# A change to a kernel

A Trainium2 kernel in raw Bass. Each change is traced through the code before it is run; then its result is given, and at the end why.

## The inputs

From the reference program:

~~~python
kernel_name = 'mk_flamingo_gated_d1_seqx_r8_024e00'
~~~

The reference program's inputs, by name, type and shape:

~~~text
x: float32 [32, 56, 128]
ctx_1024: float32 [32, 1500, 128]
g_xattn: float32 [1]
g_ffn: float32 [1]
L0_xattn_Wq: float32 [128, 1024]
L0_xattn_Wk: float32 [128, 1024]
L0_xattn_Wv: float32 [128, 1024]
L0_xattn_Wo: float32 [1024, 128]
L0_ffn_gamma1: float32 [128]
L0_ffn_Wq: float32 [128, 128]
L0_ffn_bq: float32 [128]
L0_ffn_Wdown: float32 [128, 64]
L0_ffn_bdown: float32 [64]
L0_ffn_Wup: float32 [64, 256]
L0_ffn_bup: float32 [256]
L0_ffn_Wo: float32 [128, 128]
L0_ffn_bo: float32 [128]
L0_ffn_gamma2: float32 [128]
L0_ffn_Wg: float32 [128, 8]
L0_ffn_bg: float32 [8]
L0_ffn_We: float32 [8, 128, 128]
~~~

## The kernel

This version passes the check below. Parts that the changes do not touch are left out, as marked.

~~~python
from contextlib import ExitStack
import numpy as np
import concourse.bass as bass
from concourse import mybir
ALU = mybir.AluOpType
ACT = mybir.ActivationFunctionType
AX = mybir.AxisListType
F32 = mybir.dt.float32
BF16 = mybir.dt.bfloat16
S = 56
D = 128
NP = 16
G = 64
TG = G + S
T = 2 * S
GT = 2 * T
DK = 64
C = 8
NT = 14
FH = 16
FD = 8
E = 8
# ... lines 23 to 26 left out
XB = 4
# ... lines 28 to 38 left out
TILE_AT = {first_step(f): f for f in range(NT)}
LAST_STEP = first_step(NT - 1) + 2
TAIL = 14
END = 16
# ... lines 43 to 50 stand in the diff
def bank_uses():
    uses, count, ys = {}, [0, 0], [0]
    def fill(name, b):
        count[b] += 1
        uses[name] = (b, count[b], ys[0] if b == 0 else 0)
    def fills(kind, g, which):
# ... lines 57 to 78 left out
USES = bank_uses()
def build(nc, xp, x_t, ctx_t, wq, wk, wv, wo, fw, fup, fdn, fwe, out):
    with ExitStack() as stack:
        def sb(name, shape, dt=F32):
            return stack.enter_context(nc.sbuf_tensor(name, shape, dt))
        def two(name, shape, dt=F32):
            return [sb(f"{name}_{i}", shape, dt) for i in range(2)]
        def sem(name):
            return stack.enter_context(nc.semaphore(name))
        ps_a = stack.enter_context(nc.psum_tensor("ps_a", [128, 2, 512], F32))
        ps_b = stack.enter_context(nc.psum_tensor("ps_b", [128, 2, 512], F32))
        ps_c = stack.enter_context(nc.psum_tensor("ps_c", [128, 2, 512], F32))
        ps_e = stack.enter_context(nc.psum_tensor("ps_e", [128, 2, 512], F32))
        ident = sb("ident", [128, 128])
# ... lines 93 to 113 left out
        bias = sb("bias", [128, 3 * D])
# ... lines 115 to 131 left out
        exb = [sb(f"exb_{i}", [128, E + 2, D]) for i in range(XB)]
# ... lines 133 to 139 left out
        fqkv = two("fqkv", [128, 3 * D])
        prod1 = sb("prod1", [128, FH, FH, FD])
        prod2 = sb("prod2", [128, FH, FD, FH])
        lmax = two("lmax", [128, FH])
        e_sb = two("e_sb", [128, FH, FH])
# ... lines 145 to 150 left out
        r2 = two("r2", [128, 1])
        x2T = two("x2T", [128, 128])
        glog = two("glog", [128, E])
        gmax = two("gmax", [128, 1])
        gexp = two("gexp", [128, E])
        gsum = two("gsum", [128, 1])
        ginv = two("ginv", [128, 1])
        gate = two("gate", [128, E])
        out_sb = two("out_sb", [128, D])
        loads = """wk0_in wk1_in wq0_in wq1_in cT0_in cT_in xT0_in xT_in xp0_in xp_in wv_in wo_in fw_in fup_in fdn_in fwe_in""".split()
        names = """consts mask_ready pads_zeroed
            wq_centred wqc_copied_act wqc_copied_dve up_made bias_copied w1_ready wx_made wx_ready wo_scaled
            bdb_ready experts_scaled g2_scaled gates_ready
            a0_full a1_full a0_free a1_free
            moments1 var1 rstd1_ready
            scores_made nmax_ready shifted probs_exp psum_ready prinv_ready norm_dve norm_pool
# ... lines 167 to 173 stand in the diff
        a_full = (s["a0_full"], s["a1_full"])
        stored = (s["stored0"], s["stored1"])
        a_free = (s["a0_free"], s["a1_free"])
        def score_banks(p):
# ... lines 178 to 183 stand in the diff
            sp.dma_start(wk_sb[:, 0:4, :], wk[:, 0:512].rearrange("d (c f) -> d c f", c=4)).then_inc(s["wk0_in"], 16)
            sp.dma_start(cT[:, 0:GT + G - S], ctx_t[:, 0:GT + G - S]).then_inc(s["cT0_in"], 16)
            sp.dma_start(wq_sb[:, 0:4, :], wq[:, 0:512].rearrange("d (c f) -> d c f", c=4)).then_inc(s["wq0_in"], 16)
            sp.dma_start(xp_sb[:, 0:2, :], xp[:, 0:2, :]).then_inc(s["xp0_in"], 16)
            sp.dma_start(wv_sb[:, :, :], wv.rearrange("d (r n) -> d r n", r=2)).then_inc(s["wv_in"], 16)
            sp.dma_start(xT[:, GT:], x_t[:, GT:]).then_inc(s["xT_in"], 16)
            sp.dma_start(cT[:, GT + G - S:], ctx_t[:, GT + G - S:]).then_inc(s["cT_in"], 16)
            sp.dma_start(wo_sb[:, :, :], wo.rearrange("(c p) f -> p c f", c=C)).then_inc(s["wo_in"], 16)
            sp.dma_start(fw_sb[:, :], fw).then_inc(s["fw_in"], 16)
            sp.dma_start(fup_sb[0:L + 1, :], fup).then_inc(s["fup_in"], 16)
            sp.dma_start(fdn_sb[0:L, :], fdn).then_inc(s["fdn_in"], 16)
            sp.dma_start(xp_sb[:, 2:NP, :], xp[:, 2:NP, :]).then_inc(s["xp_in"], 16)
            sp.dma_start(fwe_sb[:, :, :], fwe.rearrange("e d f -> d e f")).then_inc(s["fwe_in"], 16)
# ... lines 197 to 202 stand in the diff
            for b in range(2):
                sp.wait_ge(stored[b], 8 * NT)
        @block.gpsimd
        def _(pool):
            nc.gpsimd.memset(minus_half[:, :], -0.5)
            nc.gpsimd.memset(ident[:, :], 0.0).then_inc(s["consts"], 1)
            pool.wait_ge(s["consts"], 1)
            nc.gpsimd.affine_select(out=ident[:, :], in_=ident[:, :], compare_op=ALU.not_equal, fill=1.0,
# ... lines 211 to 213 left out
            nc.gpsimd.tensor_scalar(cmat[:, :], ident[:, :], 1.0 / D, 1.0, ALU.subtract, ALU.mult).then_inc(s["consts"], 1)
# ... lines 215 to 220 left out
            nc.gpsimd.tensor_copy(ident_b[:, :], ident[:, :]).then_inc(s["consts"], 1)
            pool.wait_ge(s["consts"], 7)
            nc.gpsimd.tensor_copy(hide_b[:, :, :], hide[:, :].unsqueeze(1).to_broadcast([128, C, S])).then_inc(s["mask_ready"], 1)
            def row_scales(lo, hi, n):
                pool.wait_ge(s["moments1"], hi)
                nc.gpsimd.tensor_scalar(ve1[:, lo:hi], mv1[:, lo:hi, 1], LN_EPS, float(DK), ALU.add, ALU.mult).then_inc(s["var1"], 1)
                pool.wait_ge(s["var1"], n)
                nc.gpsimd.tensor_tensor(rstd1[:, lo:hi], ve1[:, lo:hi], minus_half[:, lo:hi], ALU.pow).then_inc(s["rstd1_ready"], 1)
            def norm(p):
                pool.wait_ge(s["prinv_ready"], p + 1)
                pr = probs[p % 2]
                nc.gpsimd.tensor_tensor(pr[0:TG, NC:C, :, 0:S], pr[0:TG, NC:C, :, 0:S],
                                        prinv[p % 2][0:TG, NC:C, :].unsqueeze(3).to_broadcast([TG, C - NC, 2, S]),
                                        ALU.mult).then_inc(s["norm_pool"], 1)
            def products(f):
                pool.wait_ge(s["qkv_ready"], f + 1)
# ... lines 237 to 257 stand in the diff
                pool.wait_ge(s["hi_ready"], f + 1)
                nc.gpsimd.tensor_tensor(x[:, 0:5, :], x[:, 0:5, :], x[:, 5:10, :], ALU.add).then_inc(s["sum5"], 1)
                pool.wait_ge(s["sum5"], f + 1)
                nc.gpsimd.tensor_tensor(x[:, 0:2, :], x[:, 0:2, :], x[:, 2:4, :], ALU.add).then_inc(s["sum2"], 1)
                pool.wait_ge(s["sum2"], f + 1)
                nc.gpsimd.tensor_tensor(x[:, 0, :], x[:, 0, :], x[:, 1, :], ALU.add).then_inc(s["sum1"], 1)
                pool.wait_ge(s["sum1"], f + 1)
                if f >= 2:
                    pool.wait_ge(stored[f % 2], 16 * (f // 2))
                nc.gpsimd.tensor_tensor(out_sb[f % 2][:, :], x[:, 0, :], x[:, 4, :], ALU.add).then_inc(s["out_ready"], 1)
            def first_scale(f):
                pool.wait_ge(s["dvar_ready"], f + 1)
                nc.gpsimd.tensor_tensor(ve2[f % 2][:, :], eps2[:, :], dvar[f % 2][:, :].to_broadcast([128, 2]), ALU.add).then_inc(s["var2"], 1)
                pool.wait_ge(s["var2"], f + 1)
                nc.gpsimd.tensor_tensor(rstd2[f % XB][:, :], ve2[f % 2][:, :], minus_half[:, 0:2], ALU.pow).then_inc(s["rstd2_ready"], 1)
            def second_scale(f):
                pool.wait_ge(s["ssq_ready"], f + 1)
                nc.gpsimd.tensor_tensor(r2[f % 2][:, :], ssq[f % 2][:, :], minus_half[:, 0:1], ALU.pow).then_inc(s["r2_ready"], 1)
# ... lines 276 to 283 left out
                nc.gpsimd.tensor_tensor(x[:, E, :], x[:, E, :], x[:, E + 1, :], ALU.add).then_inc(s["last_base"], 1)
# ... lines 285 to 288 left out
            for t in range(2, TAIL):
                fa, fb, fc, fd = (TILE_AT.get(t - k) for k in range(4))
# ... lines 291 to 296 left out
                if fc is not None:
                    second_scale(fc)
                if fa is not None:
                    first_scale(fa)
                if fb is not None:
                    weighted(fb)
                if fc is not None:
                    gating(fc)
            for t in range(TAIL, END):
                fa, fb, fc, fd = (TILE_AT.get(t - k) for k in range(4))
                products(fb)
                outputs(fd)
                norm(t)
                second_scale(fc)
                first_scale(fa)
                weighted(fb)
# ... lines 313 to 331 stand in the diff
            act.dma_start(xT[:, 0:GT], x_t[:, 0:GT]).then_inc(s["xT0_in"], 16)
            act.dma_start(wq_sb[:, 4:8, :], wq[:, 512:1024].rearrange("d (c f) -> d c f", c=4)).then_inc(s["wq1_in"], 16)
            act.wait_ge(s["consts"], 1)
            nc.scalar.activation(junk[:, 0:1], minus_half[:, 0:1], ACT.Exp)
            def project(kind, g, k):
                b, n, _ = USES[kind, g, k]
# ... lines 338 to 341 left out
                nc.scalar.copy(dst[:, 2 * k:2 * k + 2, :],
                               ps_a[:, b, 0:2 * GT].rearrange("p (c t) -> p c t", c=2)).then_inc(a_free[b], 1)
            def values(p, bt):
                b, n, _ = USES["v", p, bt]
                act.wait_ge(a_full[b], n)
                nc.scalar.copy(v_sb[p % 2][:, bt, :, :], ps_a[:, b, :].rearrange("p (c d) -> p c d", c=C)).then_inc(a_free[b], 1)
# ... lines 348 to 352 left out
            def exps(p):
                act.wait_ge(s["shifted"], p + 1)
                act.wait_ge(s["rstd1_ready"], 1 if p < 2 else 2)
                nc.scalar.activation(probs[p % 2][0:TG, :, :, 0:S].rearrange("p c r k -> p r c k"),
                                     score_banks(p)[0:TG, :, 0:C * S].rearrange("p r (c k) -> p r c k", c=C), ACT.Exp,
                                     scale=rstd1[0:TG, p:p + 1]).then_inc(s["probs_exp"], 1)
            def turned_probs(p):
                for half, (made, ready) in enumerate((("p_lo", "pT_lo"), ("p_hi", "pT_hi"))):
                    act.wait_ge(s[made], p + 1)
                    nc.scalar.copy(
                        probsT[p % 2][:, half * 4:(half + 1) * 4, :].rearrange("p c (b q) -> p c b q", b=2),
                        score_banks(p)[:, half, :].rearrange("p (c b q) -> p c b q", c=4, b=2)[:, :, :, 0:S]).then_inc(s[ready], 1)
            def x1_copy(f):
                act.wait_ge(s["f1_made"], f + 1)
                if f >= XB:
                    act.wait_ge(s["out_ready"], f - XB + 1)
                x1 = ps_e[:, f % 2, 0:D]
                nc.scalar.activation(shade[:, :], x1, ACT.Copy, scale=-1.0 / D, accum_out=nmean[f % 2][:, :]).then_inc(s["nmean_ready"], 1)
                nc.scalar.copy(exb[f % XB][:, E + 1, :], x1).then_inc(s["x1_copied"], 1)
                act.wait_ge(s["nmean_ready"], f + 1)
                nc.scalar.activation(xc[f % XB][:, :], x1, ACT.Identity, bias=nmean[f % 2][:, :]).then_inc(s["centred"], 1)
                nc.scalar.activation(shade[:, :], x1, ACT.Square, bias=nmean[f % 2][:, :], accum_out=dvar[f % 2][:, :]).then_inc(s["dvar_ready"], 1)
            def kv_copy(f):
                act.wait_ge(s["qkv_ready"], f + 1)
                nc.scalar.copy(ps_e[:, f % 2, 2 * D:4 * D], fqkv[f % 2][:, D:3 * D]).then_inc(s["kv_copied"], 1)
            def head_exps(f):
                act.wait_ge(s["lshift_ready"], f + 1)
                nc.scalar.activation(e_sb[f % 2][:, :, :].rearrange("p h g -> p (h g)"), ps_e[:, f % 2, 0:2 * D], ACT.Exp,
                                     scale=float(FD) ** -0.5).then_inc(s["e_ready"], 1)
            def o_copy(f):
                act.wait_ge(s["o_turned"], f + 1)
                nc.scalar.copy(oT[f % 2][:, :], ps_c[:, 0, 0:128]).then_inc(s["oT_ready"], 1)
            def squares(f):
                if f == 0:
                    act.wait_ge(s["g2_scaled"], 1)
                act.wait_ge(s["x2_ready"], f + 1)
                nc.scalar.activation(junk[:, :], x2[f % 2][:, :], ACT.Square, accum_out=ssq[f % 2][:, :]).then_inc(s["ssq_ready"], 1)
                nc.scalar.activation(exb[f % XB][:, E, :], x2[f % 2][:, 0:D], ACT.Copy, scale=gates[:, 2:3]).then_inc(s["x2_scaled"], 1)
            def x2_copy(f):
                act.wait_ge(s["x2_turned"], f + 1)
# ... lines 393 to 399 stand in the diff
                act.wait_ge(s["hi_made" if half else "lo_made"], f + 1)
                for e in range(4 * half, 4 * half + 4):
# ... lines 402 to 407 stand in the diff
            nc.scalar.copy(wqc[:, 0:4, :], ps_e[:, 0, :].rearrange("p (c f) -> p c f", c=4)).then_inc(s["wqc_copied_act"], 1)
            for k in range(4):
                project("q", 0, k)
            values(0, 0)
            values(0, 1)
            exps(0)
            exps(1)
# ... lines 415 to 418 left out
            values(1, 0)
            values(1, 1)
            turned_probs(0)
            for k in range(4):
                project("k", 1, k)
            turned_probs(1)
# ... lines 425 to 428 left out
            for t in range(2, TAIL):
                fa, fb, fc = (TILE_AT.get(t - k) for k in range(3))
                if fc is not None:
                    o_copy(fc)
                if t < NP:
                    exps(t)
                for fill in PROJECT_AT.get(t, ()):
# ... lines 436 to 445 stand in the diff
                    values(t, 0)
                    values(t, 1)
                    turned_probs(t)
                if fc is not None:
                    gate_exps(fc)
# ... lines 451 to 499 stand in the diff
        def _(dve):
            for i in range(2):
                nc.vector.memset(probs[i][:, :, :, S:G], 0.0).then_inc(s["pads_zeroed"], 1)
# ... lines 503 to 505 left out
            def rows(lo, hi):
                for p in range(lo, hi):
                    ins = nc.vector.bn_stats(st1[:, p, :], xp_sb[:, p, :])
                return ins
# ... lines 510 to 516 left out
            def norm(p):
# ... lines 518 to 521 left out
                nc.vector.tensor_tensor(pr[0:TG, 0:NC, :, 0:S], pr[0:TG, 0:NC, :, 0:S],
                                        prinv[p % 2][0:TG, 0:NC, :].unsqueeze(3).to_broadcast([TG, NC, 2, S]),
                                        ALU.mult).then_inc(s["norm_dve"], 1)
            def new_x1(p):
                dve.wait_ge(s["y_made"], p + 1)
                nc.vector.scalar_tensor_tensor(out=x1T[:, p * T:(p + 1) * T], in0=ps_a[:, 0, 0:T], scalar=gates[:, 0:1],
                                               in1=xT[:, p * T:(p + 1) * T], op0=ALU.mult, op1=ALU.add).then_inc(s["x1T_ready"], 1)
            def scaled_qkv(f):
                dve.wait_ge(s["rstd2_ready"], f + 1)
                nc.vector.scalar_tensor_tensor(out=fqkv[f % 2][:, :], in0=ps_e[:, f % 2, D:4 * D], scalar=rstd2[f % XB][:, 1:2],
                                               in1=bias[:, :], op0=ALU.mult, op1=ALU.add).then_inc(s["qkv_ready"], 1)
# ... lines 533 to 545 stand in the diff
                nc.vector.tensor_reduce(ps_e[:, f % 2, 0:2 * D].rearrange("p (h g) -> p h g", h=FH), prod1[:, :, :, :],
                                        AX.X, ALU.add).then_inc(s["logit_ready"], 1)
            def shifted_logits(f):
                lg = ps_e[:, f % 2, 0:2 * D].rearrange("p (h g) -> p h g", h=FH)
# ... lines 550 to 552 left out
                nc.vector.tensor_tensor(lg, lg, lmax[f % 2][:, :].unsqueeze(2).to_broadcast([128, FH, FH]),
                                        ALU.subtract).then_inc(s["lshift_ready"], 1)
            def weighted(f):
# ... lines 556 to 568 stand in the diff
            def head_sums(f):
                dve.wait_ge(s["prod2_ready"], f + 1)
                dve.wait_ge(s["prod2_pool"], f + 1)
                nc.vector.tensor_reduce(ps_e[:, f % 2, 0:D].rearrange("p (h d) -> p h d", h=FH), prod2[:, :, :, :],
                                        AX.X, ALU.add).then_inc(s["oraw_ready"], 1)
            def normed_heads(f):
                dve.wait_ge(s["oraw_ready"], f + 1)
                dve.wait_ge(s["einv_ready"], f + 1)
                nc.vector.tensor_tensor(onorm[f % 2][:, :].rearrange("p (h d) -> p h d", h=FH), ps_e[:, f % 2, 0:D].rearrange("p (h d) -> p h d", h=FH),
                                        einv[f % 2][:, :].unsqueeze(2).to_broadcast([128, FH, FD]), ALU.mult).then_inc(s["onorm_ready"], 1)
            def new_x2(f):
                dve.wait_ge(s["o_made"], f + 1)
                nc.vector.scalar_tensor_tensor(out=x2[f % 2][:, 0:D], in0=xc[f % XB][:, :], scalar=rstd2[f % XB][:, 0:1], in1=ps_c[:, 1, 0:D],
                                               op0=ALU.mult, op1=ALU.add).then_inc(s["x2_ready"], 1)
            def gate_logits(f):
                dve.wait_ge(s["glog_made"], f + 1)
                dve.wait_ge(s["r2_ready"], f + 1)
                nc.vector.scalar_tensor_tensor(out=glog[f % 2][:, :], in0=ps_c[:, 1, 256:256 + E], scalar=r2[f % 2][:, :],
                                               in1=fw_sb[:, COL_BG:COL_BG + E], op0=ALU.mult, op1=ALU.add).then_inc(s["glog_ready"], 1)
                dve.wait_ge(s["glog_ready"], f + 1)
                nc.vector.tensor_reduce(gmax[f % 2][:, :], glog[f % 2][:, :], AX.X, ALU.max, negate=True).then_inc(s["gmax_ready"], 1)
            def gate_sum(f):
                dve.wait_ge(s["gexp_ready"], f + 1)
                nc.vector.reciprocal(ginv[f % 2][:, :], gsum[f % 2][:, :]).then_inc(s["ginv_ready"], 1)
# ... lines 593 to 599 stand in the diff
                dve.wait_ge(s["last_base"], 1)
                dve.wait_ge(s["gate_ready"], f + 1)
                dve.wait_ge(s["hi_made"], f + 1)
                for e in range(4, E):
                    if e > 4:
                        dve.wait_ge(s["last_acc"], e - 4)
                    nc.vector.scalar_tensor_tensor(out=x[:, E, :], in0=expert_banks(f)[:, 1, (e - 4) * D:(e - 3) * D], scalar=gate[f % 2][:, e:e + 1],
                                                   in1=x[:, E, :], op0=ALU.mult, op1=ALU.add).then_inc(s["last_acc"], 1)
            def last_sums(f):
                x = exb[f % XB]
                dve.wait_ge(s["lo_ready"], f + 1)
                nc.vector.tensor_tensor(x[:, 0:2, :], x[:, 0:2, :], x[:, 2:4, :], ALU.add).then_inc(s["last_half"], 1)
                dve.wait_ge(s["last_half"], 1)
                nc.vector.tensor_tensor(x[:, 0, :], x[:, 0, :], x[:, 1, :], ALU.add).then_inc(s["last_sum"], 1)
                dve.wait_ge(s["last_acc"], 4)
                dve.wait_ge(s["last_sum"], 1)
                dve.wait_ge(stored[f % 2], 16 * (f // 2))
                nc.vector.tensor_tensor(out_sb[f % 2][:, :], x[:, 0, :], x[:, E, :], ALU.add).then_inc(s["last_out"], 1)
# ... lines 618 to 620 left out
            for p in range(2):
                ins = nc.vector.bn_aggr(mv1[:, p, :], st1[:, p, :])
# ... lines 623 to 648 left out
            for p in range(2, NP):
                ins = nc.vector.bn_aggr(mv1[:, p, :], st1[:, p, :])
# ... lines 651 to 659 left out
            for t in range(2, TAIL):
                fa, fb, fc = (TILE_AT.get(t - k) for k in range(3))
                if t < NP:
                    score_max(t)
                if fb is not None:
                    products(fb)
                if t <= NP:
                    new_x1(t - 1)
                if fb is not None:
                    logits(fb)
                if fc is not None:
                    new_x2(fc)
# ... lines 672 to 674 left out
                if fb is not None:
                    shifted_logits(fb)
                if fc is not None:
# ... lines 678 to 729 stand in the diff
            last_gating(last)
            last_experts(last)
            last_sums(last)
        @block.tensor
        def _(pe):
            pe.wait_ge(s["consts"], 2)
            nc.tensor.matmul(ps_b[:, 0, :], ident[:, :], ident[:, :].unsqueeze(1).to_broadcast([128, 4, 128]), start=True, stop=True)
            def mm(o, lhsT, rhs, start=True, stop=True):
                return nc.tensor.matmul(o, lhsT, rhs, start=start, stop=stop, skip_group_check=True)
            def free_bank(b, n, ys):
                if n > 1:
                    pe.wait_ge(a_free[b], n - 1)
                if ys:
                    pe.wait_ge(s["x1T_ready"], ys)
            def project(kind, g, k):
# ... lines 745 to 747 left out
                for j in range(2):
                    ins = mm(ps_a[:, b, j * GT:(j + 1) * GT], w[:, 2 * k + j, :], src[:, g * GT:(g + 1) * GT])
                ins.then_inc(a_full[b], 1)
            def values(p, bt):
                b, n, ys = USES["v", p, bt]
                free_bank(b, n, ys)
                t0 = (2 * p + bt) * S
                for r in range(2):
                    ins = mm(ps_a[r * G:(r + 1) * G, b, :], cT[:, t0:t0 + G], wv_sb[:, r, :])
                ins.then_inc(a_full[b], 1)
            def scores(p):
# ... lines 759 to 767 left out
                for ch in range(C):
                    for bt, r in ((0, 0), (1, 1), (1, 0), (0, 1)):
                        t = slice(t0 + bt * S, t0 + (bt + 1) * S)
                        ins = mm(banks[bt * G:bt * G + S, r, ch * S:(ch + 1) * S], q[r * G:(r + 1) * G, ch, t],
                                 k[r * G:(r + 1) * G, ch, t], start=False, stop=False)
                ins.then_inc(s["scores_made"], 1)
            def shift(p):
                pe.wait_ge(s["nmax_ready"], p + 1)
                for r in range(2):
                    ins = mm(score_banks(p)[0:TG, r, 0:C * S], ident_b[0:TG, 0:TG],
                             nmax[p % 2][0:TG, r, :].unsqueeze(2).to_broadcast([TG, C, S]), start=False)
                ins.then_inc(s["shifted"], 1)
            def turn_probs(p):
                pe.wait_ge(s["norm_dve"], p + 1)
                pe.wait_ge(s["norm_pool"], p + 1)
                for ch in range(C):
                    ins = nc.tensor.transpose(score_banks(p)[:, ch // 4, ch % 4 * 128:ch % 4 * 128 + TG],
# ... lines 785 to 787 left out
            def attend(p):
# ... lines 789 to 794 left out
                for ch in range(4):
                    for bt in range(2):
                        for half, r in ((0, 0), (0, 1), (1, 1), (1, 0)):
                            c, j = 4 * half + ch, half ^ r
                            ins = mm(ps_a[j * G:(j + 1) * G, USES["o", p, half][0], ch * T + bt * S:ch * T + (bt + 1) * S],
# ... lines 800 to 802 left out
            def new_y(p):
# ... lines 804 to 807 left out
                for ch in range(C):
                    ins = mm(ps_a[:, 0, 0:T], wo_sb[:, ch, :], aT[p % 2][:, ch, :], start=(ch == 0), stop=(ch == C - 1))
# ... lines 810 to 817 left out
            def turn_o(f):
                pe.wait_ge(s["onorm_ready"], f + 1)
                if f > 0 and f - 1 in BIG:
                    pe.wait_ge(s["x2T_ready"], f)
                elif f > 0:
                    pe.wait_ge(s["lo_ready"], f)
                nc.tensor.transpose(ps_c[:, 0, 0:128], onorm[f % 2][:, :], ident[:, :]).then_inc(s["o_turned"], 1)
            def bias_o(f):
                if f > 0 and f - 1 in BIG:
                    pe.wait_ge(s["glog_ready"], f)
                elif f > 0:
                    pe.wait_ge(s["hi_ready"], f)
                else:
                    pe.wait_ge(s["wo_scaled"], 2)
                mm(ps_c[:, 1, 0:D], ident[:, :], fw_sb[:, COL_BO:COL_BO + D], stop=False)
            def new_o(f):
                pe.wait_ge(s["oT_ready"], f + 1)
                mm(ps_c[:, 1, 0:D], oT[f % 2][:, :], fw_sb[:, COL_WO:COL_WO + D], start=False).then_inc(s["o_made"], 1)
            def turn_x2(f):
                pe.wait_ge(s["x2_ready"], f + 1)
                nc.tensor.transpose(ps_c[:, 0, 128:256], x2[f % 2][:, 0:D], ident[:, :]).then_inc(s["x2_turned"], 1)
            def gate_logits(f):
                pe.wait_ge(s["x2T_ready"], f + 1)
                mm(ps_c[:, 1, 256:256 + E], x2T[f % 2][:, :], fwg_sb[:, :]).then_inc(s["glog_made"], 1)
            def expert_half(f, n):
                if f not in BIG:
                    pe.wait_ge(s["glog_ready"], f + 1)
                elif BIG[f] == "a":
# ... lines 846 to 851 stand in the diff
                    pe.wait_ge(s["pT_hi"], NP)
                    if f - 2 in BIG:
                        pe.wait_ge(s["lo_ready"], f - 1)
                        pe.wait_ge(s["hi_ready"], f - 1)
                mm(expert_banks(f)[:, n, :], x2T[f % 2][:, :], fwe_sb[:, n * 4:(n + 1) * 4, :].rearrange("p e f -> p (e f)")).then_inc(s["hi_made" if n else "lo_made"], 1)
            def logit_sums(f):
# ... lines 858 to 873 stand in the diff
                    mm(ps_e[:, f % 2, 0:128], ident[:, :], ident[:, :])
            pe.wait_ge(s["cT0_in"], 16)
            for k in range(4):
                if k % 2 == 0:
                    pe.wait_ge(s["wk1_in" if k else "wk0_in"], 16)
                project("k", 0, k)
            pe.wait_ge(s["consts"], 4)
            for n in range(2):
                pe.wait_ge(s["wq1_in" if n else "wq0_in"], 16)
                mm(ps_e[:, n, :], cmat[:, :], wq_sb[:, 4 * n:4 * n + 4, :].rearrange("p c f -> p (c f)")).then_inc(s["wq_centred"], 1)
# ... lines 884 to 889 left out
            for b in range(2):
                pe.wait_ge(a_free[b], 4)
# ... lines 892 to 920 left out
            for t in range(2, TAIL):
                fa, fc = TILE_AT.get(t), TILE_AT.get(t - 2)
# ... lines 923 to 942 left out
                if t < NP:
                    values(t, 0)
                    values(t, 1)
                if fc is not None:
                    gate_logits(fc)
                if t < NP:
                    turn_probs(t)
                if fc is not None:
                    if fc == 0:
                        pe.wait_ge(s["experts_scaled"], 1)
                    expert_half(fc, 0)
                if t < NP:
                    attend(t)
                if fc is not None:
                    expert_half(fc, 1)
            for t in range(TAIL, END):
# ... lines 959 to 1006 stand in the diff
    def rows(a, n):
        return np.ascontiguousarray(np.broadcast_to(np.asarray(a).reshape(1, -1), (n, np.asarray(a).size)))
    i = {k: np.asarray(v) for k, v in inputs.items()}
# ... lines 1010 to 1015 left out
    wo = i["L0_xattn_Wo"].reshape(C, 2, DK, D).copy()
# ... lines 1017 to 1039 left out
~~~

## The check

Each version is built for the chip and then run in the instruction-level simulator with its race detector on. The run must end, and the outputs must be finite and agree with the reference within bounds. A version can fail by a data race, a semaphore race, a deadlock, NaN or inf, wrong values, a read of memory that it has not written, or a refusal by the build. The simulator fills memory that was never written with NaN and refuses most reads of bytes that still belong to an earlier tile. The race detector takes semaphore waits and drains, with what follows from them, as order. Queue order serves between TensorE's matmuls and transposes, except in the row-tile case below; on another engine it does not order a compute instruction's write after an earlier compute instruction's read, whatever the distance. It also counts as data races, when nothing orders them, two engines on one PSUM bank and 32-partition quadrant, reads included; two matmuls from different row tiles of one tiling mode into one bank and quadrant; and two Pool instructions in which different Q7 cores both read or both write the same 16 partitions, the cores being counted from each operand's start partition. A wait on an engine's compute instruction covers its earlier compute instructions. Most reads of SBUF or PSUM bytes last written under another tensor's name are refused, padding included.

## Change 1, to the kernel above

~~~diff
--- before.py
+++ after.py
@@ -43,8 +43,8 @@
 LATE = 10
 HP_LATE = 8
 HQ_LATE = 5
-PE_LOGITS = (10, 11, 12)
-PE_MIXED = (12,)
+PE_SUMS = (12,)
+PE_OUT = (10, 11, 12)
 BIG = {11: "b", 12: "a", 13: "b"}
 STAY_WARM = 4
 PROJECT_AT = {t: [("qk"[t % 2], t // 2 + 1, n) for n in range(4)] for t in range(2, NP - 2)}
@@ -167,7 +167,7 @@
             p_lo p_hi pT_lo pT_hi y_made x1T_ready
             f1_made x1_copied nmean_ready dvar_ready centred var2 rstd2_ready qkv_ready kv_copied prod1_pool prod1_ready logit_ready
             lmax_ready lshift_ready e_ready esum_ready prod2_ready prod2_pool einv_ready oraw_ready onorm_ready
-            o_turned oT_ready o_made x2_ready x2_scaled last_base last_acc last_half last_sum last_out ssq_ready r2_ready x2_turned x2T_ready
+            o_turned oT_ready o_made x2_ready x2_scaled last_base last_acc last_half last_sum last_out out_summed late_out ssq_ready r2_ready x2_turned x2T_ready
             glog_made glog_ready gmax_ready gexp_ready ginv_ready gate_ready lo_made hi_made lo_ready hi_ready
             sum5 sum2 sum1 out_ready stored0 stored1""".split()
         s = {n: sem(n) for n in loads + names}
@@ -178,6 +178,30 @@
             return ps_c if p == 1 else ps_b
         def expert_banks(f):
             return {"a": ps_a, "b": ps_b}[BIG[f]] if f in BIG else ps_c
+        prod1_d = prod1[:, :, :, :].rearrange("p a b c -> p (a b c)").rearrange("p (d h g) -> p d h g", d=FD, h=FH)
+        prod2_g = prod2[:, :, :, :].rearrange("p a b c -> p (a b c)").rearrange("p (g h d) -> p g h d", g=FH, h=FH)
+        def logit_products(f, lo, hi, k, q):
+            n = hi - lo
+            if f in PE_SUMS:
+                return (prod1_d[:, :, lo:hi, :],
+                        k.rearrange("p (g d) -> p d g", g=FH).unsqueeze(2).to_broadcast([128, FD, n, FH]),
+                        q.rearrange("p (h d) -> p d h", h=n).unsqueeze(3).to_broadcast([128, FD, n, FH]))
+            return (prod1[:, lo:hi, :, :],
+                    k.rearrange("p (g d) -> p g d", g=FH).unsqueeze(1).to_broadcast([128, n, FH, FD]),
+                    q.rearrange("p (h d) -> p h d", h=n).unsqueeze(2).to_broadcast([128, n, FH, FD]))
+        def head_products(f, lo, hi, v):
+            n = hi - lo
+            if f in PE_SUMS:
+                return (prod2_g[:, :, lo:hi, :],
+                        e_sb[f % 2][:, lo:hi, :].rearrange("p h g -> p g h").unsqueeze(3).to_broadcast([128, FH, n, FD]),
+                        v.rearrange("p (d g) -> p g d", d=FD).unsqueeze(2).to_broadcast([128, FH, n, FD]))
+            return (prod2[:, lo:hi, :, :],
+                    e_sb[f % 2][:, lo:hi, :].unsqueeze(2).to_broadcast([128, n, FD, FH]),
+                    v.rearrange("p (d g) -> p d g", d=FD).unsqueeze(1).to_broadcast([128, n, FD, FH]))
+        def gate_exp(f):
+            return ps_c[:, 1, 256 + E:256 + 2 * E] if f == NT - 1 else gexp[f % 2][:, :]
+        def out_sum(f):
+            return ps_a[:, 1, 0:D] if f == PE_OUT[0] else ps_e[:, 0, 0:D]
         block = stack.enter_context(nc.Block())
         @block.sync
         def _(sp):
@@ -197,6 +221,8 @@
             for f in range(NT):
                 if f == NT - 1:
                     sp.wait_ge(s["last_out"], 1)
+                elif f in PE_OUT:
+                    sp.wait_ge(s["late_out"], f - PE_OUT[0] + 1)
                 else:
                     sp.wait_ge(s["out_ready"], f + 1)
                 sp.dma_start(out[f * 128:(f + 1) * 128, :], out_sb[f % 2][:, :]).then_inc(stored[f % 2], 16)
@@ -237,21 +263,15 @@
                 if f > 0:
                     pool.wait_ge(s["logit_ready"], f)
                 hp, t = product_heads(f)[0], fqkv[f % 2]
-                nc.gpsimd.tensor_tensor(
-                    prod1[:, 0:hp, :, :],
-                    t[:, D:2 * D].rearrange("p (g d) -> p g d", g=FH).unsqueeze(1).to_broadcast([128, hp, FH, FD]),
-                    t[:, 0:hp * FD].rearrange("p (h d) -> p h d", h=hp).unsqueeze(2).to_broadcast([128, hp, FH, FD]),
-                    ALU.mult).then_inc(s["prod1_pool"], 1)
+                o, k, q = logit_products(f, 0, hp, t[:, D:2 * D], t[:, 0:hp * FD])
+                nc.gpsimd.tensor_tensor(o, k, q, ALU.mult).then_inc(s["prod1_pool"], 1)
             def weighted(f):
                 pool.wait_ge(s["e_ready"], f + 1)
                 if f > 0:
                     pool.wait_ge(s["oraw_ready"], f)
                 hq = product_heads(f)[1]
-                nc.gpsimd.tensor_tensor(
-                    prod2[:, 0:hq, :, :],
-                    e_sb[f % 2][:, 0:hq, :].unsqueeze(2).to_broadcast([128, hq, FD, FH]),
-                    fqkv[f % 2][:, 2 * D:3 * D].rearrange("p (d g) -> p d g", d=FD).unsqueeze(1).to_broadcast([128, hq, FD, FH]),
-                    ALU.mult).then_inc(s["prod2_pool"], 1)
+                o, e, v = head_products(f, 0, hq, fqkv[f % 2][:, 2 * D:3 * D])
+                nc.gpsimd.tensor_tensor(o, e, v, ALU.mult).then_inc(s["prod2_pool"], 1)
             def outputs(f):
                 x = exb[f % XB]
                 pool.wait_ge(s["lo_ready"], f + 1)
@@ -313,19 +333,16 @@
                 gating(fc)
             last, prior, third = NT - 1, NT - 2, NT - 3
             products(prior)
-            outputs(third - 1)
+            second_scale(third)
             first_scale(last)
-            second_scale(third)
             weighted(prior)
             products(last)
             gating(third)
             weighted(last)
             second_scale(prior)
-            outputs(third)
             gating(prior)
             second_scale(last)
             last_residual(last)
-            outputs(prior)
         @block.scalar
         def _(act):
             act.dma_start(wk_sb[:, 4:8, :], wk[:, 512:1024].rearrange("d (c f) -> d c f", c=4)).then_inc(s["wk1_in"], 16)
@@ -393,7 +410,7 @@
                 nc.scalar.copy(x2T[f % 2][:, :], ps_c[:, 0, 128:256]).then_inc(s["x2T_ready"], 1)
             def gate_exps(f):
                 act.wait_ge(s["gmax_ready"], f + 1)
-                nc.scalar.activation(gexp[f % 2][:, :], glog[f % 2][:, :], ACT.Exp, bias=gmax[f % 2][:, :],
+                nc.scalar.activation(gate_exp(f), glog[f % 2][:, :], ACT.Exp, bias=gmax[f % 2][:, :],
                                      accum_out=gsum[f % 2][:, :]).then_inc(s["gexp_ready"], 1)
             def experts(f, half):
                 act.wait_ge(s["gate_ready"], f + 1)
@@ -402,6 +419,10 @@
                     last = nc.scalar.activation(exb[f % XB][:, e, :], expert_banks(f)[:, half, e % 4 * D:(e % 4 + 1) * D],
                                                 ACT.Copy, scale=gate[f % 2][:, e:e + 1])
                 last.then_inc(s["hi_ready" if half else "lo_ready"], 1)
+            def late_out(f):
+                act.wait_ge(s["out_summed"], f - PE_OUT[0] + 1)
+                act.wait_ge(stored[f % 2], 16 * (f // 2))
+                nc.scalar.copy(out_sb[f % 2][:, :], out_sum(f)).then_inc(s["late_out"], 1)
             for k in range(4):
                 project("k", 0, k)
             act.wait_ge(s["wq_centred"], 1)
@@ -436,10 +457,9 @@
                     project(*fill)
                 if fc is not None:
                     squares(fc)
+                    x2_copy(fc)
                 if fa is not None:
                     x1_copy(fa)
-                if fc is not None:
-                    x2_copy(fc)
                 if fb is not None:
                     head_exps(fb)
                 if t < NP:
@@ -451,49 +471,51 @@
                 if t < NP:
                     attended(t, 0)
                     attended(t, 1)
-                if fc is not None:
-                    experts(fc, 1)
                 if fa is not None:
                     kv_copy(fa)
                 if fc is not None:
                     experts(fc, 0)
+                    experts(fc, 1)
             for t in range(TAIL, END):
                 fa, fb, fc = (TILE_AT.get(t - k) for k in range(3))
                 o_copy(fc)
+                exps(t)
+                x2_copy(fc)
+                squares(fc)
+                x1_copy(fa)
+                turned_probs(t)
                 values(t, 0)
-                exps(t)
-                x1_copy(fa)
-                squares(fc)
-                x2_copy(fc)
                 head_exps(fb)
                 values(t, 1)
-                turned_probs(t)
                 gate_exps(fc)
                 attended(t, 0)
                 attended(t, 1)
                 kv_copy(fa)
+                experts(fc, 1)
                 experts(fc, 0)
-                experts(fc, 1)
             last, prior, third = NT - 1, NT - 2, NT - 3
             o_copy(third)
             x1_copy(last)
+            squares(third)
             x2_copy(third)
-            squares(third)
             head_exps(prior)
             kv_copy(last)
             gate_exps(third)
-            head_exps(last)
-            o_copy(prior)
+            late_out(PE_OUT[0])
             experts(third, 1)
             experts(third, 0)
+            o_copy(prior)
+            head_exps(last)
             squares(prior)
             x2_copy(prior)
+            late_out(third)
+            gate_exps(prior)
+            experts(prior, 1)
+            experts(prior, 0)
             o_copy(last)
-            gate_exps(prior)
             squares(last)
             x2_copy(last)
-            experts(prior, 1)
-            experts(prior, 0)
+            late_out(prior)
             gate_exps(last)
             experts(last, 0)
         @block.vector
@@ -533,13 +555,10 @@
             def products(f):
                 hp = product_heads(f)[0]
                 dve.wait_ge(s["kv_copied"], f + 1)
-                if f - 1 in PE_LOGITS:
+                o, k, q = logit_products(f, hp, FH, ps_e[:, f % 2, 2 * D:3 * D], fqkv[f % 2][:, hp * FD:D])
+                if f - 1 in PE_SUMS:
                     dve.wait_ge(s["logit_ready"], f)
-                nc.vector.tensor_tensor(
-                    prod1[:, hp:FH, :, :],
-                    ps_e[:, f % 2, 2 * D:3 * D].rearrange("p (g d) -> p g d", g=FH).unsqueeze(1).to_broadcast([128, FH - hp, FH, FD]),
-                    fqkv[f % 2][:, hp * FD:D].rearrange("p (h d) -> p h d", h=FH - hp).unsqueeze(2).to_broadcast([128, FH - hp, FH, FD]),
-                    ALU.mult).then_inc(s["prod1_ready"], 1)
+                nc.vector.tensor_tensor(o, k, q, ALU.mult).then_inc(s["prod1_ready"], 1)
             def logits(f):
                 dve.wait_ge(s["prod1_ready"], f + 1)
                 dve.wait_ge(s["prod1_pool"], f + 1)
@@ -556,13 +575,10 @@
                 hq = product_heads(f)[1]
                 dve.wait_ge(s["e_ready"], f + 1)
                 nc.vector.tensor_reduce(esum[f % 2][:, :], e_sb[f % 2][:, :, :], AX.X, ALU.add).then_inc(s["esum_ready"], 1)
-                if f - 1 in PE_MIXED:
+                if f - 1 in PE_SUMS:
                     dve.wait_ge(s["oraw_ready"], f)
-                nc.vector.tensor_tensor(
-                    prod2[:, hq:FH, :, :],
-                    e_sb[f % 2][:, hq:FH, :].unsqueeze(2).to_broadcast([128, FH - hq, FD, FH]),
-                    ps_e[:, f % 2, 3 * D:4 * D].rearrange("p (d g) -> p d g", d=FD).unsqueeze(1).to_broadcast([128, FH - hq, FD, FH]),
-                    ALU.mult).then_inc(s["prod2_ready"], 1)
+                o, e, v = head_products(f, hq, FH, ps_e[:, f % 2, 3 * D:4 * D])
+                nc.vector.tensor_tensor(o, e, v, ALU.mult).then_inc(s["prod2_ready"], 1)
             def head_scales(f):
                 dve.wait_ge(s["esum_ready"], f + 1)
                 nc.vector.reciprocal(einv[f % 2][:, :], esum[f % 2][:, :]).then_inc(s["einv_ready"], 1)
@@ -593,7 +609,7 @@
             def last_gating(f):
                 dve.wait_ge(s["ginv_ready"], f + 1)
                 dve.wait_ge(s["r2_ready"], f + 1)
-                nc.vector.tensor_scalar(gate[f % 2][:, :], gexp[f % 2][:, :], ginv[f % 2][:, :], r2[f % 2][:, :],
+                nc.vector.tensor_scalar(gate[f % 2][:, :], gate_exp(f), ginv[f % 2][:, :], r2[f % 2][:, :],
                                         ALU.mult, ALU.mult).then_inc(s["gate_ready"], 1)
             def last_experts(f):
                 x = exb[f % XB]
@@ -678,52 +694,52 @@
                     gate_logits(fc)
                 if fb is not None:
                     weighted(fb)
+                    head_scales(fb)
                 if fc is not None:
                     gate_sum(fc)
                 if fa is not None:
                     scaled_qkv(fa)
                 if fb is not None:
-                    head_scales(fb)
                     head_sums(fb)
                     normed_heads(fb)
             for t in range(TAIL, END):
                 fa, fb, fc = (TILE_AT.get(t - k) for k in range(3))
                 score_max(t)
+                products(fb)
                 new_x1(t - 1)
-                products(fb)
                 new_x2(fc)
                 prob_sums(t)
                 norm(t)
+                logits(fb)
+                gate_logits(fc)
                 shifted_logits(fb)
-                gate_logits(fc)
+                scaled_qkv(fa)
                 weighted(fb)
-                scaled_qkv(fa)
+                head_scales(fb)
                 gate_sum(fc)
-                if fb not in PE_MIXED:
-                    head_sums(fb)
-                head_scales(fb)
+                head_sums(fb)
                 normed_heads(fb)
             last, prior, third = NT - 1, NT - 2, NT - 3
+            products(prior)
             new_x1(NP - 1)
-            products(prior)
             new_x2(third)
             shifted_logits(prior)
+            gate_logits(third)
             scaled_qkv(last)
+            gate_sum(third)
             weighted(prior)
             products(last)
-            gate_logits(third)
+            logits(last)
             head_scales(prior)
-            logits(last)
+            normed_heads(prior)
             shifted_logits(last)
-            normed_heads(prior)
-            gate_sum(third)
+            new_x2(prior)
             weighted(last)
-            new_x2(prior)
+            gate_logits(prior)
             head_scales(last)
+            gate_sum(prior)
             head_sums(last)
             normed_heads(last)
-            gate_logits(prior)
-            gate_sum(prior)
             new_x2(last)
             gate_logits(last)
             gate_sum(last)
@@ -846,6 +862,7 @@
                     pe.wait_ge(s["x2T_ready"], f + 1)
                     pe.wait_ge(s["x1T_ready"], NP)
                     pe.wait_ge(a_free[n], USES["y", NP - 1][n])
+                    pe.wait_ge(s["late_out"], 1)
                 else:
                     pe.wait_ge(s["x2T_ready"], f + 1)
                     pe.wait_ge(s["pT_lo"], NP)
@@ -858,16 +875,28 @@
                 pe.wait_ge(s["prod1_ready"], f + 1)
                 pe.wait_ge(s["prod1_pool"], f + 1)
                 for d in range(FD):
-                    ins = mm(ps_e[:, f % 2, 0:2 * D], ident[:, :], prod1[:, :, :, d].rearrange("p h g -> p (h g)"),
+                    ins = mm(ps_e[:, f % 2, 0:2 * D], ident[:, :], prod1_d[:, d, :, :].rearrange("p h g -> p (h g)"),
                              start=(d == 0), stop=(d == FD - 1))
                 ins.then_inc(s["logit_ready"], 1)
             def head_sums(f):
                 pe.wait_ge(s["prod2_ready"], f + 1)
                 pe.wait_ge(s["prod2_pool"], f + 1)
                 for g in range(FH):
-                    ins = mm(ps_e[:, f % 2, 0:D], ident[:, :], prod2[:, :, :, g].rearrange("p h d -> p (h d)"),
+                    ins = mm(ps_e[:, f % 2, 0:D], ident[:, :], prod2_g[:, g, :, :].rearrange("p h d -> p (h d)"),
                              start=(g == 0), stop=(g == FH - 1))
                 ins.then_inc(s["oraw_ready"], 1)
+            def output_sums(f):
+                pe.wait_ge(s["lo_ready"], f + 1)
+                pe.wait_ge(s["hi_ready"], f + 1)
+                if f == PE_OUT[0]:
+                    pe.wait_ge(a_free[1], USES["y", NP - 1][1])
+                else:
+                    pe.wait_ge(s["onorm_ready"], 13)
+                    if f > PE_OUT[1]:
+                        pe.wait_ge(s["late_out"], f - PE_OUT[0])
+                for e in range(E + 2):
+                    ins = mm(out_sum(f), ident[:, :], exb[f % XB][:, e, :], start=(e == 0), stop=(e == E + 1))
+                ins.then_inc(s["out_summed"], 1)
             def stay_warm(f):
                 pe.wait_ge(s["onorm_ready"], f + 1)
                 for _n in range(STAY_WARM):
@@ -959,48 +988,49 @@
                 fa, fb, fc = TILE_AT.get(t), TILE_AT.get(t - 1), TILE_AT.get(t - 2)
                 scores(t)
                 new_y(t - 1)
+                turn_o(fc)
                 shift(t)
                 bias_o(fc)
-                turn_o(fc)
-                values(t, 0)
                 new_o(fc)
                 first(fa)
                 turn_x2(fc)
-                if fb in PE_LOGITS:
-                    logit_sums(fb)
+                values(t, 0)
                 gate_logits(fc)
                 values(t, 1)
                 turn_probs(t)
                 expert_half(fc, 1)
+                expert_half(fc, 0)
                 attend(t)
-                expert_half(fc, 0)
             last, prior, third = NT - 1, NT - 2, NT - 3
             new_y(NP - 1)
+            bias_o(third)
             turn_o(third)
-            bias_o(third)
             new_o(third)
             first(last)
+            turn_x2(third)
             logit_sums(prior)
-            turn_x2(third)
+            gate_logits(third)
+            output_sums(PE_OUT[0])
             expert_half(third, 1)
-            gate_logits(third)
+            expert_half(third, 0)
             head_sums(prior)
             bias_o(prior)
             turn_o(prior)
-            expert_half(third, 0)
             new_o(prior)
+            output_sums(third)
             turn_x2(prior)
+            gate_logits(prior)
+            expert_half(prior, 1)
             expert_half(prior, 0)
-            gate_logits(prior)
+            bias_o(last)
             stay_warm(prior)
-            bias_o(last)
             turn_o(last)
             new_o(last)
-            expert_half(prior, 1)
+            output_sums(prior)
             turn_x2(last)
             gate_logits(last)
+            expert_half(last, 1)
             expert_half(last, 0)
-            expert_half(last, 1)
 def kernel(**inputs):
     import concourse.bacc as bacc
     from concourse.bass_utils import run_bass_kernel_spmd
~~~

### Trace

1. Hunks in order.
 - Constants: `PE_SUMS = (12,)` and `PE_OUT = (10, 11, 12)` replace `PE_LOGITS` and `PE_MIXED`.
 - Semaphores: `out_summed` and `late_out` are added.
 - Views: `prod1_d` and `prod2_g` give d-major and g-major layouts for tile 12. `gate_exp(13)` is `ps_c[:, 1, 264:272]`. `out_sum(10)` is `ps_a[:, 1, 0:128]`; `out_sum(11)` and `out_sum(12)` are `ps_e[:, 0, 0:128]`.
 - SP: the stores of tiles 10 to 12 wait on `late_out`.
 - Pool: products use the helpers, and `outputs` of tiles 10, 11, 12 is removed.
 - ACT: `gate_exps` gets a new destination, `late_out` is added, and the main loop, tail and epilogue are reordered.
 - DVE: helper products, waits keyed on `PE_SUMS`, `logits(fb)` added to the tail, reordering.
 - PE: `expert_half` for "a" waits `late_out >= 1`; `logit_sums` and `head_sums` read the new views; `output_sums` is added; tail and epilogue are reordered.

2. Tile schedule. The epilogue calls `first(last)`, and its `third`, `prior`, `last` are 11, 12, 13. So t=14 has fa=11, fb=10, fc=9, fd=8 and t=15 has fa=12, fb=11, fc=10, fd=9. Pool `outputs` therefore covers tiles 0 to 9 and `out_ready` ends at 10. SP needs `out_ready` up to 10 for tile 9. `x1_copy(13)` needs `out_ready >= 13 - 4 + 1 = 10`. Both counts are met.

3. New product layouts: do Pool and DVE parts, or old and new layouts, overlap unordered? For f=12 Pool takes heads 0:hp and DVE hp:16 of `prod1_d`, which are disjoint. Pool waits `logit_ready >= 12`. For DVE, the reader of tile 11 is DVE's own `logits(11)`; the wait by which `shifted_logits(11)` follows it would lie in omitted lines, so that edge is not visible here. For f=13 both engines wait `logit_ready >= 13`, after the PE reads. For `prod2`, `normed_heads(11)` waits `oraw_ready >= 12` on DVE before `weighted(12)`. For f=13 the `PE_SUMS` wait on `oraw_ready` of 13 covers the return to the old layout. No fault is shown.

4. The tail's ACT order puts `turned_probs(t)` before `values(t, 0)`, while PE issues `values(t,0)`, `values(t,1)`, then `turn_probs(t)`. Can that lock? PE's second fill needs only its own bank's previous release if the two fills lie in different banks. The bank table is in omitted lines, so nothing stronger can be stated; no cycle is visible.

5. Epilogue progress. `x2_copy(11)` follows `x1_copy(13)`, and PE issues `first(last)` before `turn_x2(third)`, so both progress. `gate_exps(11)` follows `kv_copy(13)`, whose `qkv_ready >= 14` comes from `scaled_qkv(last)`, placed before DVE's `gate_sum(third)`. `normed_heads(12)` needs PE `head_sums(12)`, which lies after `output_sums(10)` and the experts of 11; those need nothing later from DVE. No cycle appears.

6. `output_sums(10)`: it waits `lo_ready` and `hi_ready` of 11, so all ten `exb[2]` rows are written, since ACT's x1 and x2 rows precede the expert copies. It waits for the last release of `ps_a` bank 1. `late_out(10)` reads that bank after `out_summed >= 1`, and `stored[0] >= 80` covers tiles 0, 2, 4, 6, 8. The next writer of the bank, `expert_half(12, ...)`, waits `late_out >= 1`. This bank is closed.

7. `gate_exp(13)`: ACT writes fp32 in `ps_c` bank 1 after `gmax_ready`, which follows `glog_ready` and thus PE's `gate_logits(last)`. The later PE writes go to `ps_b`. `last_gating` waits `ginv_ready`, which follows `gexp_ready`. An fp32 ACT write and one DVE PSUM input are legal by the Trainium skill's PSUM page.

8. `output_sums(11)` into `ps_e[:, 0, 0:128]`. Tile 12 owned this bank; `onorm_ready >= 13` comes after `normed_heads(12)`, DVE's last read of it, with `weighted(12)` earlier. The sum raises `out_summed` to 2. ACT then runs `late_out(third)`, which waits `out_summed >= 2` and `stored[1] >= 80`, reads `ps_e[:, 0, 0:128]` and raises `late_out` to 2.

9. Who next writes bank 0 of `ps_e`? The PE list after `output_sums(third)` is `turn_x2(prior)`, `gate_logits(prior)`, both `expert_half(prior, ...)`, `bias_o(last)`, `stay_warm(prior)`, and only later `output_sums(prior)`. `stay_warm(12)` runs four times `mm(ps_e[:, f % 2, 0:128], ident[:, :], ident[:, :])`, and 12 % 2 = 0. That is the same bank and the very columns `late_out(11)` copies, with `start=True` overwriting them. Its only wait is `onorm_ready >= 13`, which `output_sums(11)` had already met.

10. Does a wait on the way order ACT's read before it?
 - `turn_x2(prior)`: `x2_ready >= 13`, from DVE `new_x2(prior)`.
 - `gate_logits(prior)`: `x2T_ready >= 13`, from ACT `x2_copy(prior)`, which ACT issues just before `late_out(third)`, so it does not cover it.
 - `expert_half(prior)`: `late_out >= 1`, met by tile 10.
 - `bias_o(last)`: 12 is in `BIG`, so `glog_ready >= 13`, from DVE `gate_logits(prior)`. That needs `glog_made` and `r2_ready >= 13`; the latter needs `ssq_ready` from `squares(prior)`, again before `late_out(third)`. DVE's earlier `weighted(last)` needs `e_ready >= 14` from `head_exps(last)`, also earlier on ACT. Pool before `second_scale(prior)` has `gating(third)` and `weighted(last)`, fed by operations earlier than that read.
 None reaches `late_out` = 2. The wait `late_out >= f - PE_OUT[0]` = 2 stands only in `output_sums(12)`, behind `stay_warm`.

11. The rest: `output_sums(12)` waits `late_out >= 2`, and `late_out(12)` reads after `out_summed >= 3`; no later write to `ps_e` bank 0 is printed. That part is sound.

12. Weighing. The unordered pair is the TensorE write in `stay_warm(12)` against the ScalarE read in `late_out(11)`, on one PSUM bank and all quadrants. The Trainium skill's PSUM page says such accesses need a semaphore by bank and quadrant. The missing order holds on every schedule, so the detector should report it even if the copy happens to finish first; wrong values for tile 11 would be the secondary effect. The forecast is a data race.

Verdict before the run: it fails with a data race (chance of passing: 4 in 100).

### Result

The version failed with a data race.

~~~text
PsumBankConflict: PSUM bank conflict (core 0): PE WRITE(ps_e) and the earlier Activation READ(ps_e) both use PSUM bank 6, partitions 0-31, and nothing orders them: the earlier instruction is Activation instruction #428 and engine PE is only synchronized with Activation instructions through #427.
Prior Instruction I-1264 : ACT TensorCopy wait:S[stored1]>=80 out=[dt.float32@out_sb_1_set:[[128, 128], [1, 128]]] in=[dt.float32@ps_e_set:[[1024, 128], [1, 128]]]  update:S[late_out]++1
Current Instruction I-4226 :  PE Matmult wait:S[onorm_ready]>=13 out=[dt.float32@ps_e_set:[[1024, 128], [1, 128]]] in=[dt.float32@ident_set:[[128, 128], [1, 128]], dt.float32@ident_set:[[128, 128], [1, 128]]] start_tensor_calc=True stop_tensor_calc=True tile_size=(128, 128) tile_position=(0, 0) 
~~~

## Trying a fix

Steps 8 to 10 found it. The prior instruction is `late_out(11)`, Activation #428, waiting `stored1>=80`; the current one is the `stay_warm(12)` matmul, holding only `onorm_ready>=13`. PE is synchronized through #427, so `stay_warm` needs `late_out>=2` before its first write.

~~~diff
--- before.py
+++ after.py
@@ -900,4 +900,5 @@
             def stay_warm(f):
                 pe.wait_ge(s["onorm_ready"], f + 1)
+                pe.wait_ge(s["late_out"], f - PE_OUT[0])
                 for _n in range(STAY_WARM):
                     mm(ps_e[:, f % 2, 0:128], ident[:, :], ident[:, :])
~~~

For f=12 the new wait is `late_out >= 2`, raised by the very copy of tile 11. That copy needs `out_summed >= 2`, which PE raises earlier, and `stored[1] >= 80`, met by tiles up to 9, so no deadlock should arise. The later wait in `output_sums(12)` is unchanged. The remaining risk is a second race in the reordered epilogue that this one hid, some of it resting on left-out lines; a pass is more likely. Chance of passing: 87 in 100.

The patched version passed the check.

The pass confirms that `late_out >= 2` closes the race and that the wait brings no deadlock; the patched version was not run on a chip. The patch cures the fault. It gives up only the overlap of the filler matmuls, and the PE work queued behind them, with ACT's copy of tile 11. By the printed lines, calling `stay_warm(prior)` before `output_sums(third)` would also do; no run tested that.

## Why change 1 failed

The rule is in the Trainium skill's PSUM page: accesses by different engines to one bank and quadrant need a semaphore between them. Before the change `stay_warm` wrote the same columns, but no ACT copy read that bank so late, and the `onorm_ready` wait ordered DVE's last read.

A chip could be harmed: by that page, a TensorE write overlapping a ScalarE read raises `PSUM_COLLISION` with wrong read data, and an early matmul would overwrite tile 11's sum.

The trace in hindsight. The forecast of a data race was right, and steps 9 and 10 decided it. Step 3 falls short in "so that edge is not visible here": the wait in `shifted_logits` is left out, but another printed wait gives the order. At t=15 DVE runs `logits(11)`, then `normed_heads(11)`, whose `dve.wait_ge(s["oraw_ready"], f + 1)` waits for 12, met by the later DVE `head_sums(11)`. That covers the earlier read of `prod1` before `products(12)`. Step 4 rested on the left-out bank table, and the Pool part of step 10 on the left-out body of `gating`. The message's "through #427" settles step 10's claim that no link reaches `late_out(third)`. The patched version's pass settles, under the check, the deadlock question that step 4 left open, and it agrees with step 5.

To carry over. When a change gives a PSUM bank a new late use, look for every access by another engine to the same bank and quadrant, filler matmuls included, and check that a wait orders it against the new use and not only against the old one.
